# A change to a kernel

A Trainium2 kernel in raw Bass. Each change is traced through the code before it is run; then its result is given, and at the end why.

## The inputs

From the reference program:

~~~python
kernel_name = 'mk_gnn_resnorm_d4_gnn_r64_f66bf6'
~~~

The reference program's inputs, by name, type and shape:

~~~text
x: float32 [100000, 64]
src: int32 [25000]
dst: int32 [25000]
edge_attr_3: float32 [25000, 3]
L0_gnn_Wd1: float32 [3, 64]
L0_gnn_bd1: float32 [64]
L0_gnn_g1: float32 [64]
L0_gnn_b1: float32 [64]
L0_gnn_Wd2: float32 [64, 64]
L0_gnn_bd2: float32 [64]
L0_gnn_g2: float32 [64]
L0_gnn_b2: float32 [64]
L0_gnn_W1: float32 [64, 64]
L0_gnn_W2: float32 [64, 64]
L0_gnn_W3: float32 [64, 64]
L1_gnn_W_l: float32 [64, 64]
L1_gnn_W_r: float32 [64, 64]
L1_gnn_b: float32 [64]
L1_gnn_gamma: float32 [64]
L1_gnn_beta: float32 [64]
L2_gnn_W: float32 [1, 128]
L2_gnn_b: float32 [1]
L3_gnn_W1: float32 [128, 64]
L3_gnn_b1: float32 [128]
L3_gnn_W2: float32 [128, 128]
L3_gnn_b2: float32 [128]
L3_gnn_W3: float32 [64, 128]
L3_gnn_b3: float32 [64]
~~~

## The kernel

This version passes the check below. Parts that the changes do not touch are left out, as marked.

~~~python
import math
import concourse.bass as bass
from concourse import mybir
from contextlib import ExitStack
F32 = mybir.dt.float32
I32 = mybir.dt.int32
BF16 = mybir.dt.bfloat16
F16 = mybir.dt.float16
ALU = mybir.AluOpType
ACT = mybir.ActivationFunctionType
AX = mybir.AxisListType.X
N = 100000
E = 25000
C = 64
H = 128
P = 128
CT = 4
CE = CT * P
ITERS = -(-E // (2 * CE))
EP = ITERS * 2 * CE
NT = EP // P
# ... lines 22 to 32 left out
NODE_PAIRS = D_FULL // 2 + 1
# ... lines 34 to 53 left out
    def ps(self, name, shape, dt=F32):
        return self.ctx.enter_context(self.nc.psum_tensor(f"{self.name}_{name}", shape, dt))
# ... lines 56 to 59 left out
    def pair(self, name):
        return [self.sem(f"{name}0"), self.sem(f"{name}1")]
# ... lines 62 to 67 left out
def groups(ap, n):
    return ap.rearrange("p (n f) -> p n f", n=n)
def over(ap, f):
    return ap.unsqueeze(2).to_broadcast([ap.shape[0], ap.shape[1], f])
# ... lines 72 to 77 left out
        k.ident = k.sb("ident", [P, P])
        k.ones = k.sb("ones", [P, H])
# ... lines 80 to 92 left out
        k.center = k.sb("center", [P, P])
        k.halves = k.sb("halves", [P, 2])
# ... lines 95 to 99 left out
        k.col = k.sb("col", [P, 8])
        k.wcat = k.sb("wcat", [P, C])
        k.wbn = k.sb("wbn", [P, C])
        k.wbn_r = k.sb("wbn_r", [P, P])
# ... lines 104 to 146 left out
def index_stage(nc, k, a):
    Q = NT // 2
    with Stage(nc, "ix") as g:
        ends = g.sb("ends", [Q, 6, 2 * P], I32)
# ... lines 151 to 154 left out
        rest = g.sb("rest", [Q, 2 * P])
        rcut = [g.sb(f"rcut{n}", [Q, 2 * P], BF16) for n in range(3)]
        crow = g.sb("crow", [1, 3, Q + 1]); carry = g.sb("carry", [Q, 1])
# ... lines 158 to 165 left out
        pT = [g.ps(f"pT{h}", [P, 2, 2, Q]) for h in range(2)]
# ... lines 167 to 175 left out
                def load(dst, src):
                    sp.dma_start(dst, src).then_inc(loaded, 16)
                    n_loads.append(1)
# ... lines 179 to 368 left out
def reuse(eng, sem, value):
    if not (isinstance(value, int) and value == 0):
        eng.wait_ge(sem, value)
def last_of(j, b):
    return 2 * j + (b + 1)
# ... lines 374 to 400 left out
def edge_stage(nc, k, a):
    UNITS = 2 * ITERS
    HALF = CE // 2
    with Stage(nc, "mg") as g:
        pair = lambda name, shape, dt=F32: [g.sb(f"{name}{b}", shape, dt) for b in range(2)]
# ... lines 406 to 419 left out
        own, found, place = (g.sb(n, [P, NT]) for n in ("own", "found", "place"))
# ... lines 421 to 432 left out
        with nc.Block() as block:
# ... lines 434 to 549 left out
            def _(act_):
                s = nc.scalar
                def sides(u):
                    act_.wait_ge(y_in[u % 4], 16 * (u // 4 + 1))
                    reuse(act_, e["ranked"], max(0, u - 2))
                    for h in range(2):
                        s.activation(sg[u % 3][h][:, :], y[u % 4][0:100, :], ACT.Sign, scale=32.0,
                                     bias=k.starts[:, h:h + 1]).then_inc(e["sides"], 1)
# ... lines 558 to 576 left out
                for j in range(ITERS):
                    for hf in range(2):
# ... lines 579 to 582 left out
                        s.activation(act[j % 2][hf][:, :], pt[hf][:, 0:HALF], ACT.Gelu, scale=k.col[:, 0:1],
                                     bias=k.col[:, 1:2]).then_inc(e["gelu1"], 1)
# ... lines 585 to 594 left out
                for j in range(ITERS):
                    if j:
                        sides(ITERS + j)
                    for hf in range(2):
                        m = 2 * j + hf
                        act_.wait_ge(e["turned"], m + 1)
                        s.activation(k.z[:, m * HALF:(m + 1) * HALF], pt[hf][:, 0:HALF], ACT.Gelu, scale=k.col[:, 2:3],
                                     bias=k.col[:, 3:4]).then_inc(e["gelu2"], 1)
            @block.vector
            def _(dve):
# ... lines 605 to 628 left out
                def sums(j):
                    for hf in range(2):
                        m = 2 * j + hf
                        dve.wait_ge(e["sq"], m + 1)
                        v.tensor_reduce(out=q[:, m * CT:(m + 1) * CT], in_=groups(zq[hf][:, :], CT), op=ALU.add,
                                        axis=AX).then_inc(e["sumsq"], 1)
# ... lines 635 to 678 left out
                def scale(j):
                    for hf in range(2):
                        m = 2 * j + hf
                        reuse(dve, e["turned"], max(0, m - 1))
                        v.tensor_tensor(groups(zn[hf][:, :], CT), groups(k.z[:, m * HALF:(m + 1) * HALF], CT),
                                        over(q[:, m * CT:(m + 1) * CT], C), ALU.mult).then_inc(e["scaled"], 1)
# ... lines 685 to 705 left out
class NodeLane:
# ... lines 707 to 709 left out
        self.X = [[g.sb(f"nx{w}{b}", [P, F]) for b in range(2)] for w in range(2)]
        self.Z = [g.sb(f"nz{b}", [P, NODE_ROWS // 2 * (P + 1)]) for b in range(2)]
        self.Q = [g.sb(f"nq{b}", [P, F]) for b in range(2)]
        self.ZT = [g.sb(f"nzt{b}", [P, F]) for b in range(2)]
        self.st = [g.sb(f"nst{b}", [P, 3, NODE_ROWS]) for b in range(2)]
        self.pXT = g.ps("pXT", [P, F])
        self.x_in = [g.pair(f"x_in{w}_") for w in range(2)]
# ... lines 717 to 744 left out
    def stored(self, sp):
        rest = 1 if self.first + self.count == NODE_PAIRS else 0
# ... lines 747 to 750 left out
        v, d, G = self.nc.vector, self.d, NODE_ROWS
# ... lines 752 to 821 left out
def attention_stage(nc, k, a):
    with Stage(nc, "at") as g:
        pairs = lambda name, shape, dt=F32: [g.sb(f"{name}{b}", shape, dt) for b in range(2)]
        both = lambda name, shape, dt=F32: [pairs(f"{name}{w}", shape, dt) for w in range(2)]
# ... lines 826 to 829 left out
        XF = pairs("XF", [P, CE])
# ... lines 831 to 834 left out
        S = pairs("S", [P, CE])
        Y = both("Y", [P, 2 * CT * C])
        N1 = pairs("N1", [P, 2 * CT * C])
        Q = pairs("Q", [P, 2 * CT * C])
        Z = pairs("Z", [P, CT * C])
        R = pairs("R", [P, CT * C])
        D = pairs("D", [P, CT * C])
        em = pairs("em", [P, CT * C])
        st = pairs("st", [P, 3, 2 * CT])
# ... lines 844 to 890 left out
                def step(q, r, w, more=True):
                    if q is not None and more:
                        lane.sp_load(sp, q + 1, 1 - w)
                    if r is not None:
                        lane.sp_store(sp, r)
                    edges(q, r)
                    if r is not None:
                        lane.sp_store_turned(sp, r)
# ... lines 899 to 1134 left out
def by_step(eng, step):
# ... lines 1136 to 1143 left out
def ring_uses(q, w, per):
    return per // 2 * q + (per // 2 if w else per)
# ... lines 1146 to 1163 left out
def again(q):
    return not isinstance(q, int) or q >= 2
# ... lines 1166 to 1177 left out
    def step(q, w, more=True):
# ... lines 1179 to 1199 left out
class DenseLane:
    def __init__(self, nc, g, k, n):
        G, F = NODE_ROWS, NODE_ROWS * C
        self.nc, self.k = nc, k
        sb = lambda name, shape: g.sb(f"{name}{n}", shape)
        self.X = [sb(f"X{w}_", [P, F]) for w in range(2)]
        self.X3 = [sb(f"X3{w}_", [P, F]) for w in range(2)]
        self.XF = [sb(f"XF{w}_", [P, F]) for w in range(2)]
        self.U, self.Q, self.T, self.R, self.UF, self.E, self.O, self.ZF = (
            sb(name, [P, F]) for name in ("U", "Q", "T", "R", "UF", "E", "O", "ZF"))
        self.Q4, self.Y = sb("Q4", [P, F]), sb("Y", [P, F])
        self.H1, self.H2 = sb("H1", [P, 2, F]), sb("H2", [P, 2, F])
        self.st = sb("st", [P, 8, G])
# ... lines 1213 to 1215 left out
        self.x_in = [g.sem(f"x_in{n}{w}") for w in range(2)]
# ... lines 1217 to 1283 left out
        e, st, s = self.e, self.st, self.nc.scalar
# ... lines 1285 to 1288 left out
        e, st, s = self.e, self.st, self.nc.scalar
# ... lines 1290 to 1292 left out
        e, G = self.e, NODE_ROWS
# ... lines 1294 to 1314 left out
        e, st, s = self.e, self.st, self.nc.scalar
# ... lines 1316 to 1320 left out
        e, st, s = self.e, self.st, self.nc.scalar
# ... lines 1322 to 1324 left out
        e, G = self.e, NODE_ROWS
# ... lines 1326 to 1391 left out
        e, G = self.e, NODE_ROWS
# ... lines 1393 to 1410 left out
        e, G = self.e, NODE_ROWS
# ... lines 1412 to 1431 left out
        e, st, s = self.e, self.st, self.nc.scalar
# ... lines 1433 to 1436 left out
        e, st, s = self.e, self.st, self.nc.scalar
# ... lines 1438 to 1440 left out
        e, G = self.e, NODE_ROWS
# ... lines 1442 to 1445 left out
class LaneOrder:
# ... lines 1447 to 1468 left out
    def load(self, sp, i, w):
        if not isinstance(i, int) or i < self.count:
            self.lane.sp_load(sp, i, w, i + self.first)
    def store(self, sp, i, out):
        if not isinstance(i, int) or 0 <= i < self.count:
            self.lane.sp_store(sp, i, i + self.first, out)
# ... lines 1475 to 1490 left out
def ends(t):
    return t[:, :].rearrange("p (t w c) -> p t w c", t=CT, w=2)
def mean_stage(nc, k, a):
    with Stage(nc, "me") as g:
        pairs = lambda name, shape, dt=F32: [g.sb(f"{name}{b}", shape, dt) for b in range(2)]
        both = lambda name, shape, dt=F32: [pairs(f"{name}{w}", shape, dt) for w in range(2)]
        W = both("W", [P, CT * C])
        X = both("X", [P, CE])
        S = pairs("S", [C, CE])
# ... lines 1500 to 1524 left out
        with nc.Block() as block:
# ... lines 1526 to 1531 left out
            def _(sp):
                def own_rows(q, w):
                    for b in range(2):
                        if again(q):
                            sp.wait_ge(e["masked"], 2 * q + (b - 3))
                        sp.dma_start(ends(X[w][b])[:, :, 0, :], one(by_chunk(k.d1), 2 * q + b)).then_inc(d1_in[w][b], 16)
# ... lines 1538 to 1596 left out
                def step(q, r, w):
                    if beside(q):
                        lane.act_square(act, q, w)
                    if r is not None:
                        lane.act_flat(act, r, 0)
                        lane.act_flat(act, r, 1)
                    if beside(q):
                        lane.act_dev(act, q)
# ... lines 1605 to 1654 left out
def batch_norm_stage(nc, k):
    with Stage(nc, "bn") as g:
        gw = g.sb("gw", [P, C])
        r = g.sb("r", [1, 8, C])
        pW = g.ps("pW", [P, C]); pR = g.ps("pR", [1, 2, C]); pB = g.ps("pB", [P, C])
        pC = g.ps("pC", [P, 1]); column = g.sem("column")
        prod = g.sem("prod"); steps = g.sem("steps"); ln = g.sem("ln"); fold = g.sem("fold")
        mean, ex2, var, scale, shift = (r[:, n, :] for n in range(5))
        with nc.Block() as block:
            @block.tensor
            def _(pe):
# ... lines 1666 to 1670 left out
                t.matmul(pR[:, 1, :], k.ones[:, 0:1], gw[:, :], start=True, stop=True).then_inc(prod, 1)
                pe.wait_ge(steps, 9)
                for h in range(2):
                    i = t.matmul(pC[C * h:C * h + C, 0:1], shift, k.ones[0:1, 0:1], start=True, stop=True)
                i.then_inc(column, 1)
                pe.wait_ge(fold, 1)
                t.matmul(pB[:, :], k.ones[0:1, :], scale, start=True, stop=True).then_inc(prod, 1)
            @block.scalar
            def _(act):
                act.wait_ge(steps, 5)
                nc.scalar.activation(var, var, ACT.Ln, bias=k.eps[0:1, 0:1]).then_inc(ln, 1)
                act.wait_ge(ln, 1)
                nc.scalar.activation(scale, var, ACT.Exp, scale=-0.5).then_inc(ln, 1)
            @block.vector
            def _(dve):
# ... lines 1686 to 1701 left out
                dve.wait_ge(ln, 2)
# ... lines 1703 to 1705 left out
                v.tensor_tensor(shift, shift, scale, ALU.mult).then_inc(steps, 1)
                dve.wait_ge(steps, 8)
                v.tensor_tensor(shift, shift, beta, ALU.add).then_inc(steps, 1)
                dve.wait_ge(steps, 9)
                v.memset(k.wbn_r[:, :], 0.0).then_inc(steps, 1)
                dve.wait_ge(column, 1)
                v.tensor_copy(k.col[:, 7:8], pC[:, 0:1])
                dve.wait_ge(prod, 4)
                v.tensor_tensor(k.wbn[:, :], k.wcat[:, :], pB[:, :], ALU.mult).then_inc(steps, 1)
                dve.wait_ge(steps, 11)
                v.tensor_copy(k.wbn_r[0:C, 0:C], k.wbn[0:C, :])
                v.tensor_copy(k.wbn_r[C:P, C:P], k.wbn[0:C, :])
def update_stage(nc, k):
    Q2 = NT // 2
    G = 2 * CT
# ... lines 1721 to 1730 stand in the diff
        X2 = pairs("X2", [P, G * C])
        S3 = pairs("S3", [P, CT * C])
        WT = pairs("WT", [P, CT * C])
        st = pairs("st", [P, 5, G])
        sc = pairs("sc", [P, CT])
        dot = g.sb("dot", [P, NT])
        more = g.sb("more", [Q2, 2 * P]); cum = g.sb("cum", [Q2, 2 * P])
        zero = g.sb("zero", [Q2, 2 * P])
# ... lines 1739 to 1761 stand in the diff
                def store(q):
                    for b in range(2):
                        sp.wait_ge(e["norm2"], last_of(q, b))
                        for n in range(2):
                            sp.dma_start(one(by_chunk(k.t2), 2 * q + (b + n * 2 * ITERS)),
# ... lines 1767 to 1780 stand in the diff
                    sp.wait_ge(s3_out[b], 16 * ITERS)
            @block.tensor
# ... lines 1783 to 1789 stand in the diff
                    for n in range(CT // 2):
# ... lines 1791 to 1838 stand in the diff
                s = nc.scalar
                s.preload_act_table_set(LN_EXP)
                def flat(q, b):
# ... lines 1842 to 1855 stand in the diff
                    s.activation(st[b][:, 1, :], st[b][:, 0, :], ACT.Ln, scale=2.0 ** 20).then_inc(e["ln"], 1)
# ... lines 1857 to 1866 stand in the diff
                    reuse(act, e["norm3"], 2 * r)
                    s.activation(st[b][:, 3, :], st[b][:, 2, :], ACT.Ln, scale=1.0 / C, bias=k.eps[:, 0:1])\
                        .then_inc(e["ln2"], 1)
                    s.activation(sc[b][:, :], st[b][:, 2, CT:], ACT.Ln, scale=(1.0 + EPS) / C, bias=k.eps[:, 1:2])\
                        .then_inc(e["ln3"], 1)
                    act.wait_ge(e["ln2"], last_of(r, b))
# ... lines 1873 to 1933 stand in the diff
                    v.tensor_tensor(groups(WT[b][:, :], CT), groups(X2[b][:, 0:CT * C], CT),
                                    k.w_att_d[:, :].unsqueeze(1).to_broadcast([P, CT, C]), ALU.mult)\
                        .then_inc(e["weighed"], 1)
                def dots(r, b):
                    dve.wait_ge(e["weighed"], last_of(r, b))
# ... lines 1939 to 1972 stand in the diff
                dve.wait_ge(e["tail"], 3)
                v.tensor_tensor_scan(left(cum[:, :]), left(more[:, :]), left(zero[:, :]), 1.0, ALU.mult, ALU.add)\
                    .then_inc(e["tail"], 1)
# ... lines 1976 to 1983 stand in the diff
                dve.wait_ge(e["tail"], 7)
# ... lines 1985 to 1991 stand in the diff
def attention2_stage(nc, k):
    Q2 = NT // 2
    G = 2 * CT
    with Stage(nc, "a2") as g:
        ring = lambda name, shape, dt=F32: [g.sb(f"{name}{w}", shape, dt) for w in range(2)]
        rows, dot = k.rows, k.dot
        alpha = g.sb("alpha", [P, NT])
        D = ring("D", [P, G * C])
        WS = ring("WS", [P, G * C])
        S = [g.sb(f"S{b}", [C, CE]) for b in range(2)]
        QY = g.sb("QY", [P, G * C])
        X3 = ring("X3", [P, G * C])
        D3 = ring("D3", [P, G * C])
        st = g.sb("st", [P, 2, G])
        more, ahead, behind, cumf, cumb, pre_f, pre_b, zero, lg, mf, mb, top, ex, sf, sb_, al = (
            g.sb(n, [Q2, 2 * P]) for n in ("more", "ahead", "behind", "cumf", "cumb", "pre_f", "pre_b", "zero",
                                           "lg", "mf", "mb", "top", "ex", "sf", "sb", "al"))
        row_ = {n: g.sb("row_" + n, [1, Q2 + 1]) for n in ("allf", "allb", "addf", "addb", "endf", "endb", "maxf", "maxb",
                                                          "sumf", "sumb")}
        cc = g.sb("cc", [Q2, 4])
        pQ = g.ps("pQ", [Q2, 2 * P])
        pr = [g.ps(f"pr{n}", [1, Q2]) for n in range(2)]
        pc = g.ps("pc", [Q2, 2])
        pA = [g.ps(f"pA{b}", [P, CE]) for b in range(2)]
        pB = [g.ps(f"pB{w}", [P, G * C]) for w in range(2)]
        own_in = g.pair("own_in"); x3_out = g.pair("x3_out"); d3_out = g.pair("d3_out")
        e = {n: g.sem(n) for n in ("starts", "steps", "weighed", "pe_mid", "exped", "alpha", "scaled", "turned",
                                   "summed", "back", "sq", "sumsq", "ln", "dev", "norm", "over")}
        left = lambda ap: ap[:, ::-1]
        with nc.Block() as block:
            @block.sync
            def _(sp):
                def load(q, w, used=True):
                    if used:
                        sp.wait_ge(e["back"], q - 1)
                    sp.dma_start(groups(D[w][:, :], G), one(by_pair(k.d2), q)).then_inc(own_in[w], 16)
                def store(q, w):
                    sp.wait_ge(e["norm"], q + 1)
                    sp.dma_start(one(by_pair(k.x3), q), groups(X3[w][:, :], G)).then_inc(x3_out[w], 16)
                    sp.wait_ge(e["over"], q + 1)
                    sp.dma_start(one(by_pair(k.d3), q), groups(D3[w][:, :], G)).then_inc(d3_out[w], 16)
                load(0, 0, used=False)
                load(1, 1, used=False)
                with sp.Fori(0, ITERS // 2 - 1) as j:
                    for w in range(2):
                        load(2 * j + (w + 2), w)
                        store(2 * j + w, w)
                load(ITERS - 1, 0)
                for q in range(ITERS - 3, ITERS):
                    store(q, q % 2)
# ... lines 2042 to 2045 left out
            def _(pe):
                t = nc.tensor
                pe.wait_ge(e["starts"], 8)
                t.matmul(pr[0][:, :], cumf[:, 2 * P - 1:2 * P], k.ident[0:Q2, 0:Q2], start=True, stop=True)
                t.matmul(pr[1][:, :], cumb[:, 0:1], k.ident[0:Q2, 0:Q2], start=True, stop=True).then_inc(e["pe_mid"], 1)
# ... lines 2051 to 2054 left out
                for base, ends_, rows_in in ((4, (mf, mb), ("maxf", "maxb")), (13, (sf, sb_), ("sumf", "sumb"))):
                    pe.wait_ge(e["steps"], base)
                    t.matmul(pr[0][:, :], ends_[0][:, 2 * P - 1:2 * P], k.ident[0:Q2, 0:Q2], start=True, stop=True)
                    t.matmul(pr[1][:, :], ends_[1][:, 0:1], k.ident[0:Q2, 0:Q2], start=True, stop=True)\
                        .then_inc(e["pe_mid"], 1)
                    pe.wait_ge(e["steps"], base + 4)
                    t.matmul(pc[:, 0:1], row_[rows_in[0]][:, 0:Q2], k.ones[0:1, 0:1], start=True, stop=True)
# ... lines 2062 to 2067 left out
                def turn(q, w):
                    pe.wait_ge(e["scaled"], q + 1)
# ... lines 2070 to 2077 left out
                def back(q, w):
                    pe.wait_ge(own_in[w], ring_uses(q, w, 16))
                    if not isinstance(q, int) or q >= 2:
                        pe.wait_ge(e["norm"], q - 1)
                        pe.wait_ge(e["over"], q - 1)
# ... lines 2083 to 2090 left out
                def step(q, r, w):
                    if q is not None:
                        turn(q, w)
                        back(q, w)
# ... lines 2095 to 2097 left out
            def _(act):
# ... lines 2099 to 2102 left out
                def step(q, r, w):
# ... lines 2104 to 2107 left out
                    s.activation(QY[:, :], pB[w][:, :], ACT.Square).then_inc(e["sq"], 1)
                    act.wait_ge(e["sumsq"], q + 1)
                    reuse(act, e["over"], q)
                    s.activation(st[:, 1, :], st[:, 0, :], ACT.Ln, scale=1.0 / C, bias=k.eps[:, 0:1]).then_inc(e["ln"], 1)
                    act.wait_ge(e["ln"], q + 1)
                    s.activation(st[:, 1, :], st[:, 1, :], ACT.Exp, scale=-0.5).then_inc(e["dev"], 1)
                by_step(act, step)
            @block.vector
            def _(dve):
                v = nc.vector
                v.memset(zero[:, :], 0.0).then_inc(e["starts"], 1)
                v.tensor_scalar(more[:, :], k.lastq[:, :], -1.0, 1.0, ALU.mult, ALU.add).then_inc(e["starts"], 1)
# ... lines 2120 to 2134 left out
                v.tensor_copy(row_["allf"][:, 0:Q2], pr[0][:, :]).then_inc(e["starts"], 1)
                v.tensor_copy(row_["allb"][:, 0:Q2], pr[1][:, :]).then_inc(e["starts"], 1)
# ... lines 2137 to 2149 left out
                def carries(seen, n, maskf, maskb, rowf, rowb, start, op0, op1):
                    dve.wait_ge(e["pe_mid"], seen)
                    v.tensor_copy(row_["endf"][:, 0:Q2], pr[0][:, :]).then_inc(e["steps"], 1)
                    v.tensor_copy(row_["endb"][:, 0:Q2], pr[1][:, :]).then_inc(e["steps"], 1)
# ... lines 2154 to 2156 left out
                    v.tensor_tensor_scan(left(row_[rowb][:, 0:Q2]), left(row_[maskb][:, 0:Q2]),
                                         left(row_["endb"][:, 0:Q2]), start, op0, op1).then_inc(e["steps"], 1)
# ... lines 2159 to 2194 left out
                def scale(q, w):
                    if not isinstance(q, int) or q >= 2:
                        dve.wait_ge(e["turned"], 2 * q - 2)
                    v.tensor_tensor(groups(WS[w][:, :], G), groups(rows[:, bass.ds(q * (G * C), G * C)], G),
                                    over(alpha[:, bass.ds(q * G, G)], C), ALU.mult).then_inc(e["scaled"], 1)
# ... lines 2200 to 2205 left out
                def step(q, r, w):
                    if q is not None:
                        scale(q, w)
                    if r is not None:
                        dve.wait_ge(e["sq"], r + 1)
# ... lines 2211 to 2215 left out
                    if r is not None:
                        dve.wait_ge(e["dev"], r + 1)
                        if not isinstance(r, int) or r >= 2:
                            dve.wait_ge(x3_out[1 - w], ring_uses(r, 1 - w, 16) - 16)
                        v.tensor_tensor(groups(X3[1 - w][:, :], G), groups(pB[1 - w][:, :], G), over(st[:, 1, :], C),
                                        ALU.mult).then_inc(e["norm"], 1)
                    if q is not None:
                        total(q, 1)
                    if r is not None:
                        dve.wait_ge(e["norm"], r + 1)
                        if not isinstance(r, int) or r >= 2:
                            dve.wait_ge(d3_out[1 - w], ring_uses(r, 1 - w, 16) - 16)
# ... lines 2228 to 2230 left out
def gcn1_stage(nc, k, out):
    with Stage(nc, "g1") as g:
        pairs = lambda name, shape, dt=F32: [g.sb(f"{name}{b}", shape, dt) for b in range(2)]
        both = lambda name, shape, dt=F32: [pairs(f"{name}{w}", shape, dt) for w in range(2)]
        W = both("W", [P, CE])
        T = both("T", [P, CE])
# ... lines 2237 to 2247 left out
        with nc.Block() as block:
# ... lines 2249 to 2254 left out
            def _(sp):
                def load(q, w, used=True):
                    for b in range(2):
                        i = 2 * q + b
                        if used:
                            sp.wait_ge(e["turned"], 2 * q + (b - 3))
                        sp.dma_start(ends(W[w][b])[:, :, 1, :], one(by_chunk(k.d3), i)).then_inc(own_in[w][b], 16)
# ... lines 2262 to 2267 left out
                def store(q):
                    for b in range(2):
                        sp.wait_ge(e["relu_s"], last_of(q, b))
                        sp.dma_start(one(by_chunk(k.t4), 2 * q + (b + 2 * ITERS)), groups(HS[b][:, :], CT)).then_inc(hs_out[b], 16)
                    for b in range(2):
                        sp.wait_ge(e["done_d"], last_of(q, b))
                        sp.dma_start(one(by_chunk(k.d4), 2 * q + b), groups(HD[b][:, :], CT)).then_inc(hd_out[b], 16)
                def step(q, w):
                    more = not isinstance(q, int) or q + 2 < ITERS
# ... lines 2277 to 2293 left out
            def _(pe):
                t = nc.tensor
                b1 = k.parts[:, 0:H]
                def turn(q, w, b):
                    pe.wait_ge(got[w][b], ring_count(q, w, 16 * CT))
                    pe.wait_ge(own_in[w][b], ring_count(q, w, 32))
                    reuse(pe, e["flat"], 2 * q)
                    for n in range(CT):
                        i = t.transpose(pA[b][:, n * P:n * P + P], W[w][b][:, n * P:n * P + P], k.ident[:, :])
                    i.then_inc(e["turned"], 1)
# ... lines 2304 to 2347 left out
            def _(act):
                s = nc.scalar
                s.preload_act_table_set(LN_EXP)
                def flat(q, w, b):
                    act.wait_ge(e["turned"], last_of(q, b))
                    if again(q):
                        act.wait_ge(e["product_d"], 2 * q + (b - 3))
                    s.activation(T[w][b][:, :], pA[b][:, :], ACT.Copy).then_inc(e["flat"], 1)
                def relu(q, b):
                    act.wait_ge(e["product_s"], last_of(q, b))
                    reuse(act, hs_out[b], 16 * q)
                    s.activation(HS[b][:, :], pB[b][:, :], ACT.Relu).then_inc(e["relu_s"], 1)
# ... lines 2360 to 2443 left out
def gcn2_stage(nc, k, out):
    with Stage(nc, "g2") as g:
        pairs = lambda name, shape, dt=F32: [g.sb(f"{name}{b}", shape, dt) for b in range(2)]
        both = lambda name, shape, dt=F32: [pairs(f"{name}{w}", shape, dt) for w in range(2)]
# ... lines 2448 to 2451 left out
        S = pairs("S", [P, CE])
# ... lines 2453 to 2465 left out
        with nc.Block() as block:
# ... lines 2467 to 2472 left out
            def _(sp):
# ... lines 2474 to 2482 left out
                def store(q):
                    for b in range(2):
                        sp.wait_ge(e["z_s"], last_of(q, b))
                        sp.dma_start(one(by_chunk(k.t5), 2 * q + (b + 2 * ITERS)), groups(Z[b][:, CT * C:], CT)).then_inc(zs_out[b], 16)
                        sp.wait_ge(e["z_d"], last_of(q, b))
                        sp.dma_start(one(by_chunk(k.d5), 2 * q + b), groups(Z[b][:, 0:CT * C], CT))\
                            .then_inc(zd_out[b], 16)
                def step(q, w):
                    more = not isinstance(q, int) or q + 2 < ITERS
                    if more:
                        own_rows(q + 2, w)
                    beside.load(sp, q + 2, w)
                    store(q)
                    beside.store(sp, q - 2, out)
# ... lines 2497 to 2564 left out
            def _(act):
                s = nc.scalar
                s.preload_act_table_set(LN_EXP)
                def flat(q, b):
                    act.wait_ge(e["turned_s"], last_of(q, b))
                    reuse(act, e["product_s"], 2 * q)
                    reuse(act, e["summed"], 2 * q)
                    s.activation(WF[b][:, :], pS[b][:, :], ACT.Copy).then_inc(e["flat_s"], 1)
# ... lines 2573 to 2640 left out
                def scale(q, b):
                    dve.wait_ge(e["third_d"], last_of(q, b))
                    reuse(dve, zd_out[b], 16 * q)
                    v.tensor_tensor(groups(Z[b][:, 0:CT * C], CT), groups(pD[b][:, 0:CT * C], CT),
                                    over(k.dinv2[:, bass.ds((2 * q + b) * CT, CT)], C), ALU.mult)\
                        .then_inc(e["z_d"], 1)
# ... lines 2647 to 2675 left out
def output_stage(nc, k, out):
    with Stage(nc, "ou") as g:
        pairs = lambda name, shape, dt=F32: [g.sb(f"{name}{b}", shape, dt) for b in range(2)]
        both = lambda name, shape, dt=F32: [pairs(f"{name}{w}", shape, dt) for w in range(2)]
# ... lines 2680 to 2683 left out
        T = pairs("T", [P, CE])
        O = pairs("O", [P, CT * C])
        Q = pairs("Q", [P, CT * C])
        st = pairs("st", [P, 5, CT])
# ... lines 2688 to 2699 left out
        with nc.Block() as block:
# ... lines 2701 to 2733 left out
            def _(sp):
                def load(q, w, used=True):
                    for b in range(2):
                        i = 2 * q + b
                        if used:
                            sp.wait_ge(e["turned"], 2 * q + (b - 3))
                        sp.dma_start(ends(W[w][b])[:, :, 1, :], one(by_chunk(k.d5), i)).then_inc(own_in[w][b], 16)
# ... lines 2741 to 2746 left out
                def rest(q, w):
# ... lines 2748 to 2752 left out
                def step(q, w):
                    more = not isinstance(q, int) or q + 2 < ITERS
                    if more:
                        load(q + 2, w)
                    beside.load(sp, q + 2, w)
                    if more:
                        row_in(q + 2, w)
                    beside.store(sp, q - 2, out)
# ... lines 2761 to 2772 left out
            def _(pe):
# ... lines 2774 to 2776 left out
                def turn(q, w, b):
# ... lines 2778 to 2818 left out
            def _(act):
                s = nc.scalar
                s.preload_act_table_set(LN_EXP)
                def flat(q, b):
                    act.wait_ge(e["turned"], last_of(q, b))
                    reuse(act, e["totals"], 2 * q)
                    s.activation(T[b][C:P, :], pA[b][C:P, :], ACT.Copy).then_inc(e["flat"], 1)
# ... lines 2826 to 2959 left out
def dense_stage(nc, k, out):
    G = NODE_ROWS
    with Stage(nc, "de") as g:
# ... lines 2963 to 2968 left out
        pairs = (D_FULL + 1 - BLOCKS_BESIDE) // 2
# ... lines 2970 to 2981 left out
        with nc.Block() as block:
# ... lines 2983 to 3003 left out
                def step(q, w):
                    pool.wait_ge(staged, q + 1)
                    gather(q, w, 0)
                    if not isinstance(q, int) or q < ITERS - 1:
                        stage_columns(nc, cols, 1 - w, k.pos, staged, q + 1)
                    gather(q, w, 1)
# ... lines 3010 to 3018 left out
            def _(sp):
                def load(i, w):
                    a.sp_load(sp, i, w, 2 * i + BLOCKS_BESIDE)
                    b.sp_load(sp, i, w, 2 * i + (BLOCKS_BESIDE + 1))
                def store(i):
                    a.sp_store(sp, i, 2 * i + BLOCKS_BESIDE, out)
                    if isinstance(i, int) and i == pairs - 1:
                        sp.wait_ge(a.o_out, 16 * pairs)
                    b.sp_store(sp, i, 2 * i + (BLOCKS_BESIDE + 1), out)
# ... lines 3028 to 3129 left out
            def _(dve):
# ... lines 3131 to 3169 left out
                def dots(q):
# ... lines 3171 to 3223 left out
~~~

## The check

Each version is built for the chip and then run in the instruction-level simulator with its race detector on. The run must end, and the outputs must be finite and agree with the reference within bounds. A version can fail by a data race, a semaphore race, a deadlock, NaN or inf, wrong values, a read of memory that it has not written, or a refusal by the build. The simulator fills memory that was never written with NaN and refuses most reads of bytes that still belong to an earlier tile.

## Change 1, to the kernel above

~~~diff
--- before.py
+++ after.py
@@ -1721,10 +1721,10 @@
     with Stage(nc, "up") as g:
         pairs = lambda name, shape, dt=F32: [g.sb(f"{name}{b}", shape, dt) for b in range(2)]
         both = lambda name, shape, dt=F32: [pairs(f"{name}{w}", shape, dt) for w in range(2)]
-        X = both("X", [P, CE])
-        R = both("R", [P, CT * C])
+        X = [pairs(f"X{w}_", [P, CE]) for w in range(4)]
+        R = [pairs(f"R{w}_", [P, CT * C]) for w in range(4)]
         XF = pairs("XF", [P, 6 * P])
-        U = pairs("U", [P, G * C])
+        U = both("U", [P, G * C])
         Q = pairs("Q", [P, G * C])
         T = pairs("T", [P, G * C])
         QY = pairs("QY", [P, G * C])
@@ -1739,23 +1739,38 @@
         crow = g.sb("crow", [1, 4, Q2 + 1])
         dq = k.att_d
         pX = [g.ps(f"pX{b}", [P, 2 * CE]) for b in range(2)]
-        pU = [g.ps(f"pU{b}", [P, G * C]) for b in range(2)]
-        Y = pairs("Y", [P, G * C])
-        pT = g.ps("pT", [Q2, 1])
-        x_in = [g.pair(f"x_in{w}_") for w in range(2)]
+        pU = [[g.ps(f"pU{w}{b}", [P, G * C]) for b in range(2)] for w in range(2)]
+        row_sums = [pX[b][:, 6 * P:6 * P + G] for b in range(2)]
+        Y = both("Y", [P, G * C])
+        pT = pX[1][0:Q2, 0:1]
+        x_in = [g.pair(f"x_in{w}_") for w in range(4)]
         x2_out = g.pair("x2_out"); s3_out = g.pair("s3_out")
         names = ("turned", "flat", "product", "relu", "sq", "sums", "clamped", "ln", "inv", "upright", "scaled", "mixed",
                  "sq2", "sumsq2", "ln2", "dev2", "ln3", "dev3", "norm2", "norm3", "weighed", "dot", "passed", "tail_pe",
                  "tail", "ready")
         e = {n: g.sem(n) for n in names}
+        def filled(q, w):
+            return 12 * q + (48 - 12 * w)
+        def in_three(eng, step):
+            assert ITERS % 4 == 1
+            step(0, None, None, 0)
+            step(1, 0, None, 1)
+            step(2, 1, 0, 2)
+            step(3, 2, 1, 3)
+            with eng.Fori(0, ITERS // 4 - 1) as j:
+                for w in range(4):
+                    step(4 * j + (w + 4), 4 * j + (w + 3), 4 * j + (w + 2), w)
+            step(ITERS - 1, ITERS - 2, ITERS - 3, 0)
+            step(None, ITERS - 1, ITERS - 2, 1)
+            step(None, None, ITERS - 1, 2)
         with nc.Block() as block:
             @block.sync
             def _(sp):
-                def load(q, w, used=True):
+                def load(q, w):
                     for b in range(2):
                         i = 2 * q + b
-                        if used:
-                            sp.wait_ge(e["mixed"], 2 * q + (b - 3))
+                        if not isinstance(q, int) or q >= 4:
+                            sp.wait_ge(e["mixed"], 2 * q + (b - 7))
                         sp.dma_start(ends(X[w][b])[:, :, 0, :], one(by_chunk(k.d1), i)).then_inc(x_in[w][b], 16)
                         sp.dma_start(ends(X[w][b])[:, :, 1, :], one(by_chunk(k.agg), i)).then_inc(x_in[w][b], 16)
                         sp.dma_start(groups(R[w][b][:, :], CT), one(by_chunk(k.t1), i + 2 * ITERS)).then_inc(x_in[w][b], 16)
@@ -1767,14 +1782,14 @@
                                          groups(X2[b][:, n * CT * C:(n + 1) * CT * C], CT)).then_inc(x2_out[b], 16)
                         sp.wait_ge(e["norm3"], last_of(q, b))
                         sp.dma_start(one(by_chunk(k.t3), 2 * q + (b + 2 * ITERS)), groups(S3[b][:, :], CT)).then_inc(s3_out[b], 16)
-                for q in range(2):
-                    load(q, q, used=False)
-                with sp.Fori(0, ITERS // 2 - 1) as j:
-                    for w in range(2):
-                        load(2 * j + (w + 2), w)
-                        store(2 * j + w)
+                for q in range(4):
+                    load(q, q)
+                with sp.Fori(0, ITERS // 4 - 1) as j:
+                    for w in range(4):
+                        load(4 * j + (w + 4), w)
+                        store(4 * j + w)
                 load(ITERS - 1, 0)
-                for q in range(ITERS - 3, ITERS):
+                for q in range(ITERS - 5, ITERS):
                     store(q)
                 for b in range(2):
                     sp.wait_ge(x2_out[b], 32 * ITERS)
@@ -1783,7 +1798,7 @@
             def _(pe):
                 t = nc.tensor
                 def turn(q, w, b):
-                    pe.wait_ge(x_in[w][b], ring_uses(q, w, 48))
+                    pe.wait_ge(x_in[w][b], filled(q, w))
                     reuse(pe, e["flat"], 2 * q)
                     for n in range(CT):
                         t.transpose(pX[b][:, n * P:n * P + P], X[w][b][:, n * P:n * P + P], k.ident[:, :])
@@ -1791,48 +1806,54 @@
                         i = t.transpose(pX[b][:, (CT + n) * P:(CT + n) * P + P], R[w][b][:, n * P:n * P + P],
                                         k.ident[:, :])
                     i.then_inc(e["turned"], 1)
-                def product(q, b):
+                def product(q, w, b):
                     pe.wait_ge(e["flat"], last_of(q, b))
-                    reuse(pe, e["scaled"], 2 * q)
+                    if again(q):
+                        pe.wait_ge(e["scaled"], 2 * q + (b - 3))
                     own = XF[b][:, 0:CE].rearrange("p (j h e) -> p h j e", h=2, e=P)
+                    to = pU[w % 2][b]
                     for h in range(2):
-                        t.matmul(groups(pU[b][C * h:C * h + C, 0:2 * P], 2), k.wbn[:, :], own[:, h, :, :],
+                        t.matmul(groups(to[C * h:C * h + C, 0:2 * P], 2), k.wbn[:, :], own[:, h, :, :],
                                  start=True, stop=True)
-                    t.matmul(pU[b][:, 2 * P:4 * P], k.wbn_r[:, :], XF[b][:, CE:CE + 2 * P], start=True, stop=True)\
+                    t.matmul(to[:, 2 * P:4 * P], k.wbn_r[:, :], XF[b][:, CE:CE + 2 * P], start=True, stop=True)\
                         .then_inc(e["product"], 1)
-                def sums(q, b):
-                    pe.wait_ge(e["sq"], last_of(q, b))
+                def sums(r, b):
+                    pe.wait_ge(e["sq"], last_of(r, b))
+                    reuse(pe, e["clamped"], 2 * r)
                     for n in range(CT):
-                        i = t.matmul(pU[b][:, 2 * n:2 * n + 2], Q[b][:, n * P:n * P + P], k.halves[:, :],
+                        i = t.matmul(row_sums[b][:, 2 * n:2 * n + 2], Q[b][:, n * P:n * P + P], k.halves[:, :],
                                      start=True, stop=True)
                     i.then_inc(e["sums"], 1)
-                def upright(q, b):
-                    pe.wait_ge(e["clamped"], last_of(q, b))
+                def upright(r, x, b):
+                    pe.wait_ge(e["relu"], last_of(r, b))
                     for n in range(CT):
-                        i = t.matmul(pU[b][:, n * P:n * P + P], U[b][:, n * P:n * P + P], k.center[:, :],
+                        i = t.matmul(pU[x % 2][b][:, n * P:n * P + P], U[x % 2][b][:, n * P:n * P + P], k.center[:, :],
                                      start=True, stop=True)
                     i.then_inc(e["upright"], 1)
-                def step(q, r, w):
+                def step(q, r, s, w):
                     if q is not None:
                         turn(q, w, 0)
                         turn(q, w, 1)
-                        product(q, 0)
-                        product(q, 1)
-                        for b in range(2):
-                            sums(q, b)
-                            upright(q, b)
-                by_step(pe, step)
+                    if r is not None:
+                        sums(r, 0)
+                        sums(r, 1)
+                        upright(r, w + 3, 0)
+                        upright(r, w + 3, 1)
+                    if q is not None:
+                        product(q, w, 0)
+                        product(q, w, 1)
+                in_three(pe, step)
                 pe.wait_ge(e["dot"], 2 * ITERS)
                 for h in range(2):
                     i = t.transpose(pX[0][0:Q2, h * P:h * P + P],
                                     dot[:, :].rearrange("p (q h) -> p h q", h=2)[:, h, :], k.ident[:, :])
                 i.then_inc(e["tail_pe"], 1)
                 pe.wait_ge(e["tail"], 5)
-                t.matmul(pU[0][0:1, 0:Q2], dq[:, 0:1], k.ident[0:Q2, 0:Q2], start=True, stop=True)
-                t.matmul(pU[1][0:1, 0:Q2], cum[:, 0:1], k.ident[0:Q2, 0:Q2], start=True, stop=True)\
+                t.matmul(pU[0][0][0:1, 0:Q2], dq[:, 0:1], k.ident[0:Q2, 0:Q2], start=True, stop=True)
+                t.matmul(pU[0][1][0:1, 0:Q2], cum[:, 0:1], k.ident[0:Q2, 0:Q2], start=True, stop=True)\
                     .then_inc(e["tail_pe"], 1)
                 pe.wait_ge(e["tail"], 8)
-                t.matmul(pT[:, :], crow[:, 2, 1:Q2 + 1], k.ones[0:1, 0:1], start=True, stop=True)\
+                t.matmul(pT, crow[:, 2, 1:Q2 + 1], k.ones[0:1, 0:1], start=True, stop=True)\
                     .then_inc(e["tail_pe"], 1)
             @block.scalar
             def _(act):
@@ -1842,14 +1863,15 @@
                     act.wait_ge(e["turned"], last_of(q, b))
                     reuse(act, e["product"], 2 * q)
                     s.activation(XF[b][:, :], pX[b][:, 0:6 * P], ACT.Copy).then_inc(e["flat"], 1)
-                def relu(q, b):
+                def relu(q, w, b):
                     act.wait_ge(e["product"], last_of(q, b))
-                    reuse(act, e["upright"], 2 * q)
-                    s.activation(U[b][:, :], pU[b][:, :], ACT.Relu, bias=k.col[:, 7:8]).then_inc(e["relu"], 1)
-                def square(q, b):
+                    if again(q):
+                        act.wait_ge(e["upright"], 2 * q + (b - 3))
+                    s.activation(U[w % 2][b][:, :], pU[w % 2][b][:, :], ACT.Relu, bias=k.col[:, 7:8]).then_inc(e["relu"], 1)
+                def square(q, w, b):
                     act.wait_ge(e["relu"], last_of(q, b))
                     reuse(act, e["sums"], 2 * q)
-                    s.activation(Q[b][:, :], U[b][:, :], ACT.Square).then_inc(e["sq"], 1)
+                    s.activation(Q[b][:, :], U[w % 2][b][:, :], ACT.Square).then_inc(e["sq"], 1)
                 def inverse(q, b):
                     act.wait_ge(e["clamped"], last_of(q, b))
                     reuse(act, e["scaled"], 2 * q)
@@ -1857,10 +1879,10 @@
                     act.wait_ge(e["ln"], last_of(q, b))
                     s.activation(st[b][:, 1, :], st[b][:, 1, :], ACT.Exp, scale=-0.5, bias=k.eps[:, 2:3])\
                         .then_inc(e["inv"], 1)
-                def square2(r, b):
+                def square2(r, x, b):
                     act.wait_ge(e["mixed"], last_of(r, b))
                     reuse(act, e["sumsq2"], 2 * r)
-                    s.activation(QY[b][:, :], Y[b][:, :], ACT.Square).then_inc(e["sq2"], 1)
+                    s.activation(QY[b][:, :], Y[x % 2][b][:, :], ACT.Square).then_inc(e["sq2"], 1)
                 def dev(r, b):
                     act.wait_ge(e["sumsq2"], last_of(r, b))
                     reuse(act, e["norm2"], 2 * r)
@@ -1873,61 +1895,57 @@
                     s.activation(st[b][:, 3, :], st[b][:, 3, :], ACT.Exp, scale=-0.5).then_inc(e["dev2"], 1)
                     act.wait_ge(e["ln3"], last_of(r, b))
                     s.activation(sc[b][:, :], sc[b][:, :], ACT.Exp, scale=-0.5).then_inc(e["dev3"], 1)
-                def step(q, r, w):
-                    if q is not None:
-                        flat(q, 0)
-                        flat(q, 1)
-                    if r is not None:
-                        square2(r, 0)
-                    if q is not None:
-                        relu(q, 0)
-                        square(q, 0)
-                    if r is not None:
-                        square2(r, 1)
-                    if q is not None:
-                        relu(q, 1)
-                        square(q, 1)
-                    if r is not None:
-                        dev(r, 0)
-                    if q is not None:
-                        inverse(q, 0)
-                    if r is not None:
-                        dev(r, 1)
-                    if q is not None:
-                        inverse(q, 1)
-                by_step(act, step)
+                def step(q, r, s, w):
+                    for b in range(2):
+                        if s is not None:
+                            square2(s, w + 2, b)
+                    for b in range(2):
+                        if q is not None:
+                            flat(q, b)
+                        if s is not None:
+                            dev(s, b)
+                    for b in range(2):
+                        if r is not None:
+                            inverse(r, b)
+                    for b in range(2):
+                        if q is not None:
+                            relu(q, w, b)
+                            square(q, w, b)
+                in_three(act, step)
             @block.vector
             def _(dve):
                 v = nc.vector
-                def clamp(q, b):
-                    dve.wait_ge(e["sums"], last_of(q, b))
-                    reuse(dve, e["ln"], 2 * q)
-                    v.tensor_scalar(st[b][:, 0, :], pU[b][:, 0:G], 1e-24, None, ALU.max).then_inc(e["clamped"], 1)
-                def scale(q, b):
-                    dve.wait_ge(e["upright"], last_of(q, b))
-                    dve.wait_ge(e["inv"], last_of(q, b))
-                    reuse(dve, e["mixed"], 2 * q)
-                    v.tensor_tensor(groups(T[b][:, :], G), groups(pU[b][:, :], G), over(st[b][:, 1, :], C), ALU.mult)\
-                        .then_inc(e["scaled"], 1)
-                def mix(q, w, b):
-                    dve.wait_ge(e["scaled"], last_of(q, b))
-                    reuse(dve, e["sq2"], 2 * q)
-                    v.tensor_tensor(groups(Y[b][:, 0:CT * C], CT), groups(T[b][:, 0:CT * C], CT),
-                                    ends(X[w][b])[:, :, 0, :], ALU.add)
-                    v.tensor_tensor(Y[b][:, CT * C:], T[b][:, CT * C:], R[w][b][:, :], ALU.add).then_inc(e["mixed"], 1)
+                def clamp(r, b):
+                    dve.wait_ge(e["sums"], last_of(r, b))
+                    reuse(dve, e["ln"], 2 * r)
+                    v.tensor_scalar(st[b][:, 0, :], row_sums[b], 1e-24, None, ALU.max).then_inc(e["clamped"], 1)
+                def scale(r, x, b):
+                    dve.wait_ge(e["upright"], last_of(r, b))
+                    dve.wait_ge(e["inv"], last_of(r, b))
+                    reuse(dve, e["mixed"], 2 * r)
+                    v.tensor_tensor(groups(T[b][:, :], G), groups(pU[x % 2][b][:, :], G), over(st[b][:, 1, :], C),
+                                    ALU.mult).then_inc(e["scaled"], 1)
+                def mix(r, x, b):
+                    dve.wait_ge(e["scaled"], last_of(r, b))
+                    if again(r):
+                        dve.wait_ge(e["sq2"], 2 * r + (b - 3))
+                    to, own, rest = Y[x % 2][b], X[x % 4][b], R[x % 4][b]
+                    v.tensor_tensor(groups(to[:, 0:CT * C], CT), groups(T[b][:, 0:CT * C], CT),
+                                    ends(own)[:, :, 0, :], ALU.add)
+                    v.tensor_tensor(to[:, CT * C:], T[b][:, CT * C:], rest[:, :], ALU.add).then_inc(e["mixed"], 1)
                 def sumsq2(r, b):
                     dve.wait_ge(e["sq2"], last_of(r, b))
                     reuse(dve, e["ln3"], 2 * r)
                     v.tensor_reduce(out=st[b][:, 2, :], in_=groups(QY[b][:, :], G), op=ALU.add, axis=AX)\
                         .then_inc(e["sumsq2"], 1)
-                def norm(r, b):
+                def norm(r, x, b):
                     dve.wait_ge(e["dev2"], last_of(r, b))
                     reuse(dve, x2_out[b], 32 * r)
-                    v.tensor_tensor(groups(X2[b][:, :], G), groups(Y[b][:, :], G), over(st[b][:, 3, :], C), ALU.mult)\
+                    v.tensor_tensor(groups(X2[b][:, :], G), groups(Y[x % 2][b][:, :], G), over(st[b][:, 3, :], C), ALU.mult)\
                         .then_inc(e["norm2"], 1)
                     dve.wait_ge(e["dev3"], last_of(r, b))
                     reuse(dve, s3_out[b], 16 * r)
-                    v.tensor_tensor(groups(S3[b][:, :], CT), groups(Y[b][:, CT * C:], CT), over(sc[b][:, :], C), ALU.mult)\
+                    v.tensor_tensor(groups(S3[b][:, :], CT), groups(Y[x % 2][b][:, CT * C:], CT), over(sc[b][:, :], C), ALU.mult)\
                         .then_inc(e["norm3"], 1)
                 def weigh(r, b):
                     dve.wait_ge(e["norm2"], last_of(r, b))
@@ -1939,34 +1957,28 @@
                     dve.sem_inc(e["passed"], 1)
                     v.tensor_reduce(out=dot[:, bass.ds((2 * r + b) * CT, CT)], in_=groups(WT[b][:, :], CT),
                                     op=ALU.add, axis=AX).then_inc(e["dot"], 1)
-                def step(q, r, w):
-                    if r is not None:
-                        sumsq2(r, 0)
-                    if q is not None:
-                        clamp(q, 0)
-                    if r is not None:
-                        sumsq2(r, 1)
-                    if q is not None:
-                        clamp(q, 1)
-                    if r is not None:
-                        norm(r, 0)
-                        weigh(r, 0)
-                    if q is not None:
-                        scale(q, 0)
-                        mix(q, w, 0)
-                    if r is not None:
-                        norm(r, 1)
-                        weigh(r, 1)
-                        dots(r, 0)
-                    if q is not None:
-                        scale(q, 1)
-                        mix(q, w, 1)
-                    if r is not None:
-                        dots(r, 1)
+                def step(q, r, s, w):
+                    for b in range(2):
+                        if s is not None:
+                            sumsq2(s, b)
+                        if r is not None:
+                            clamp(r, b)
+                    for b in range(2):
+                        if s is not None:
+                            norm(s, w + 2, b)
+                        if r is not None:
+                            scale(r, w + 3, b)
+                            mix(r, w + 3, b)
+                    for b in range(2):
+                        if s is not None:
+                            weigh(s, b)
+                    for b in range(2):
+                        if s is not None:
+                            dots(s, b)
                 v.memset(zero[:, :], 0.0)
                 v.memset(crow[:, 2, Q2:Q2 + 1], 0.0)
                 v.tensor_scalar(more[:, :], k.lastq[:, :], -1.0, 1.0, ALU.mult, ALU.add).then_inc(e["tail"], 1)
-                by_step(dve, step)
+                in_three(dve, step)
                 left = lambda ap: ap[:, ::-1]
                 dve.wait_ge(e["tail_pe"], 1)
                 v.tensor_tensor(dq[:, :], pX[0][0:Q2, 0:2 * P], k.lastq[:, :], ALU.mult).then_inc(e["tail"], 2)
@@ -1976,8 +1988,8 @@
                 v.tensor_tensor_scan(left(dq[:, :]), left(more[:, :]), left(dq[:, :]), 0.0, ALU.mult, ALU.add)\
                     .then_inc(e["tail"], 1)
                 dve.wait_ge(e["tail_pe"], 2)
-                v.tensor_copy(crow[:, 0, 0:Q2], pU[0][0:1, 0:Q2])
-                v.tensor_copy(crow[:, 1, 0:Q2], pU[1][0:1, 0:Q2]).then_inc(e["tail"], 1)
+                v.tensor_copy(crow[:, 0, 0:Q2], pU[0][0][0:1, 0:Q2])
+                v.tensor_copy(crow[:, 1, 0:Q2], pU[0][1][0:1, 0:Q2]).then_inc(e["tail"], 1)
                 dve.wait_ge(e["tail"], 6)
                 v.tensor_tensor_scan(left(crow[:, 2, 0:Q2]), left(crow[:, 1, 0:Q2]), left(crow[:, 0, 0:Q2]), 0.0,
                                      ALU.mult, ALU.add).then_inc(e["tail"], 1)
@@ -1985,7 +1997,7 @@
                 v.tensor_scalar(dq[:, :], dq[:, :], k.b_att[0:Q2, 0:1], None, ALU.add).then_inc(e["tail"], 1)
                 dve.wait_ge(e["tail"], 8)
                 dve.wait_ge(e["tail_pe"], 3)
-                v.tensor_copy(more[:, 0:1], pT[:, :]).then_inc(e["tail"], 1)
+                v.tensor_copy(more[:, 0:1], pT).then_inc(e["tail"], 1)
                 dve.wait_ge(e["tail"], 9)
                 v.scalar_tensor_tensor(dq[:, :], cum[:, :], more[:, 0:1], dq[:, :], ALU.mult, ALU.add)\
                     .then_inc(e["ready"], 1)
~~~

### Trace

1. Hunks, all in `update_stage`. `ITERS` = ceil(25000/1024) = 25, `CE` = 512, `G` = 8, `Q2` = 100.
- Buffers: `X`, `R` become rings of 4; `U`, `Y` rings of 2.
- PSUM and helpers: `pU` becomes 2×2; `row_sums[b]` is `pX[b][:, 768:776]`; `pT` moves into `pX[1]`; `x_in` has 4 pairs; `filled` and `in_three` are new.
- SP `load`: waits on `mixed` at `2q+b-7`; the loop runs in fours and five stores follow it.
- PE: `turn` uses `filled`; `product` waits `scaled`; `sums` writes `row_sums`; `upright` waits `relu`; new order; tail renamed.
- ACT: `relu`, `square`, `square2` use rings; new order.
- DVE: `clamp` reads `row_sums`; `scale`, `mix`, `norm` use rings; new order; tail renamed.

2. Space. Each `pX[b]` is [128, 1024] fp32, 4 KiB, two banks; two of them take 4 banks. Four `pU` of 512 fp32 take 4 more. `pT` no longer allocates, so the total is exactly 8 banks, 16 KiB. SBUF grows by 4×2 KiB (`X`), 4×1 KiB (`R`), 4 KiB (`U`) and 4 KiB (`Y`), 20 KiB; the kernel-wide total cannot be formed from the printed lines.

3. Loops. `25 % 4 == 1` holds. `Fori(0, 5)` gives q = 4..23 with `w` = q mod 4, then q = 24 with w = 0. The drain steps are (None, 24, 23, 1) and (None, None, 24, 2): r = 24 uses x = 4, s = 23 uses 3, s = 24 uses 4, all congruent to the trip. SP loads 0..3, 4..23, 24 and stores 0..19, then 20..24.

4. `filled(q, w)` = 12(q−w)+48: q=0 gives 48, q=5, w=1 gives 96, q=24, w=0 gives 336 = 7 loads × 48. Can a later load fill the count early? Load q waits `mixed` ≥ 2q+b−7 = `last_of(q-4, b)`; for q=4, b=0 that is 1. `mix(q-4)` follows `turn(q-4)` through `flat`, `product` and `scaled`, so only one use of each semaphore is in flight, and `X`, `R` are free when overwritten.

5. Deadlock over SP? Load(q+4) needs `mix(q)`, issued by DVE in step q+1, which needs `norm(q-1)` and so store(q−2), issued earlier on SP. Store(q) needs `norm(q)` in step q+2, which needs loads up to q+2 only. The chain moves forward.

6. Bank of `row_sums`. Columns 768..775 are bytes 3072..3103, the second bank of `pX[b]` (columns 512..1023). That bank is also written by the two `R` transposes in `turn`, columns `(CT + n) * P` for n = 0, 1, that is 512..767, and read by `flat` through `pX[b][:, 0:6 * P]`. All use 128 partitions, so every quadrant is shared. The Trainium skill, page "PSUM — Partial Sum Buffer", states that two engines on one bank and quadrant collide even at disjoint columns, and that the guard goes by bank. Is each pair ordered?

7. PE `sums(r, b)` against ACT `flat(q, b)`, q = r+1. In step (1, 0, None, 1) PE issues `turn(1,·,0)`, `turn(1,·,1)`, then `sums(0, 0)`. The waits of `sums(0, 0)` are `sq` ≥ 1 and `reuse(pe, e["clamped"], 0)`, which is skipped. `square(0, 0, 0)` was issued in ACT's step 0, before `flat(1, 0)`. `flat(1, 0)` waits `turned` ≥ 3 and `product` ≥ 2, both from PE work issued before `sums(0, 0)`. PE's latest wait on `flat` is ≥ 2, in `turn(1)`; the wait for 3 comes in `product(1, 1, 0)`, after `sums` and `upright`. So ACT reads the second bank of `pX[0]` once `turned` reaches 3, while PE runs six transposes for `pX[1]` and then writes columns 768..775 of that bank. No semaphore links the two in either direction.

8. The same pair at a middle trip, q = 10, r = 9: `sums(9, 0)` waits `sq` ≥ 19 and `clamped` ≥ 18; `flat(10, 0)` waits `turned` ≥ 21, `product` ≥ 20. `clamp(8)` and `square(9)` both stand upstream of `flat(10, 0)` or apart from it, so the gap recurs on every trip up to q = 24.

9. DVE `clamp(r, b)` against ACT `flat(q, b)`. `clamp(0, 0)` waits `sums` ≥ 1 and reads the same bank; `flat(1, 0)` has no wait on `clamped`, and `clamp` none on `flat`. The cited page counts read against read as a collision, so this is a second unordered pair.

10. `turn(q+1, b)` against `clamp(r, b)`. `turn(2, ·, 0)` waits `flat` ≥ 4 and comes after `product(1)`, which has no `scaled` wait since `again(1)` is false. `flat(1, 1)` precedes `inverse(0, ·)` on ACT, so nothing ties `clamp(0, 0)` to these transposes. From q = 2 on, `product(q)` waits `scaled` of trip q−2, which covers `clamp(q-2)` only, while the open read is `clamp(q-1)`. A third pair, possible on some schedules.

11. `pU` ring. `product(q)` waits `scaled` ≥ `last_of(q-2, b)`, the last reader of `pU[q%2][b]`; q=2, b=0 gives 1. `upright(r)` overwrites after `relu` ≥ `last_of(r, b)`; the removed `clamped` wait is not needed since the sums left `pU`. `scale` waits `upright`. This chain is complete.

12. `U`, `Q`, `Y`. `relu(q)` waits `upright` of q−2; `square(q-2)` is covered through `sq`, `sums(q-2)` and `upright(q-2)`, matmuls completing in program order. `square(q)` waits `sums` ≥ 2q, issued in PE step q without needing `square(q)`. `mix(r)` waits `sq2` of r−2; `norm(r-2)` also reads that `Y` slot, on DVE one step earlier. `mix(r)` follows `inv(r)`, which follows `scaled` ≥ 2r, and `scale(r-1, 1)` was issued after both `norm(r-2, ·)`; that order rests on the same engine's FIFO and is the weaker link here.

13. Tail. `pT` = `pX[1][0:100, 0:1]` is written after `tail` ≥ 8, long after `dot` ≥ 50, and read after `tail_pe` ≥ 3. `pU[0][0]`, `pU[0][1]` were last read by `scale(24)`, upstream of `dots(24)`. Operands are fp32 PSUM on TensorE and VectorE, both legal.

14. Weighing. Space fits, counts match and no wait cycle appears. The bytes of `row_sums` are disjoint from the transposed columns, and every matmul has `start=True`, so values alone would survive a simulation that ignored banks. The unordered pair of step 7 exists on every schedule and arises at q = 1, ahead of steps 9 and 10. The forecast is a data race reported as a PSUM bank conflict between `sums` and `flat` on the second bank of `pX[0]`.

Verdict before the run: it fails with a data race (chance of passing: 14 in 100).

### Result

The version failed with a data race.

~~~text
PsumBankConflict: PSUM bank conflict (core 0): Activation READ(up_pX0) and the earlier PE WRITE(up_pX0) both use PSUM bank 1, partitions 0-31, and nothing orders them: the earlier instruction is PE instruction #3364 and engine Activation is only synchronized with PE instructions through #3354.
Prior Instruction I-8699 :  PE Matmult out=[dt.float32@up_pX0_set+774:[[1024, 128], [1, 2]]] in=[dt.float32@halves_set:[[2, 128], [1, 2]], dt.float32@up_Q0_set+384:[[512, 128], [1, 128]]] start_tensor_calc=True stop_tensor_calc=True tile_size=(128, 128) tile_position=(0, 0)  update:S[up_sums]++1
Current Instruction I-9187 : ACT Activation wait:S[up_product]>=2 out=[dt.float32@up_XF0_set:[[768, 128], [1, 768]]] in=[dt.float32@up_pX0_set:[[1024, 128], [1, 768]], 0, 1, 0] func=ActivationFunctionType.Copy  update:S[up_flat]++1
~~~

## Trying a fix

Step 7 found this pair. PE #3364 is the n = 3 matmul of `sums(0, 0)`, at column 774 of `up_pX0`; the Activation read waiting `up_product` >= 2 is `flat(1, 0)`. PE #3354 is the last transpose of `turn(1, 0)`, the limit of Activation's knowledge.

~~~diff
--- before.py
+++ after.py
@@ -1800,4 +1800,6 @@
                 def turn(q, w, b):
                     pe.wait_ge(x_in[w][b], filled(q, w))
+                    if not isinstance(q, int) or q >= 1:
+                        pe.wait_ge(e["clamped"], 2 * q + (b - 1))
                     reuse(pe, e["flat"], 2 * q)
                     for n in range(CT):
@@ -1832,10 +1834,11 @@
                     i.then_inc(e["upright"], 1)
                 def step(q, r, s, w):
+                    if r is not None:
+                        sums(r, 0)
+                        sums(r, 1)
                     if q is not None:
                         turn(q, w, 0)
                         turn(q, w, 1)
                     if r is not None:
-                        sums(r, 0)
-                        sums(r, 1)
                         upright(r, w + 3, 0)
                         upright(r, w + 3, 1)
~~~

`sums(r, b)` now follows `product(r, b)`, which waited for `flat(r, b)`, and precedes `turn(q, b)`. The new wait, `clamped` >= 2q+b-1, puts `clamp(r, b)` before those transposes and, through `turned`, before `flat(q, b)`, closing steps 9 and 10 too. No cycle appears: `clamp(r, b)` needs `sums`, earlier `ln` and `sumsq2(s)`, none of which needs `turn(q)`. No space is added. Left-out lines of `weigh` and `dots` remain the main risk. Chance of passing: 85 in 100.

The patched version passed the check.

The check reports no bank conflict in the patched version, and the new wait does not deadlock. The remark before the run about left-out lines of `weigh` and `dots` is wrong: both functions are printed in full in the kernel. The hunks were not run apart, and the patched version was not run on a chip. The patch cures the fault by real order and keeps `row_sums` in `pX[b]`. It gives up overlap: the transposes of `turn(q, b)` can no longer start before `clamp(q-1, b)` is done.

## Why change 1 failed

The rule is in the Trainium skill, page "PSUM — Partial Sum Buffer", and the message agrees: two engines on one bank and quadrant must be ordered, even at disjoint columns. The kernel before the change wrote the sums into `pU[b]`, behind `relu` and `sq`, with `upright` waiting `clamped`.

On a chip, an overlap in time raises `PSUM_COLLISION` (status 1004) and can corrupt the read.

The trace in hindsight. Steps 6 and 7 decided it, naming the reported pair, bank and trip. Step 12 is wrong to say the `Y` order "rests on the same engine's FIFO": semaphores close it. `dev(r-1, b)` waits `norm2` and `norm3` ≥ 2(r−1), and `norm(r-1, b)` waits `dev2` ahead of `mix(r, b)`; for r = 2 both values are 2. The further pairs of steps 9 and 10 follow from the code but were not reported, and the patched version orders them with the new wait on `clamped`. Step 2 left the SBUF total open; the build accepted it. Step 14's claim that values would survive without bank checks was not run.

To carry over. When a small PSUM result is moved into spare columns of another PSUM tensor, compute which 2 KiB bank those columns fall in. Then check that semaphores, together with program order on each engine, order each new writer and reader against every other engine's access to that bank in the same 32-partition quadrants, including accesses from the neighbouring pipeline trip.
